# A change to a kernel

A Trainium2 kernel in raw Bass. Each change is traced through the code before it is run; then its result is given, and at the end why.

## The inputs

From the reference program:

~~~python
kernel_name = 'mk_gnn_resnorm_d4_gnn_r64_7ea0d1'
~~~

The reference program's inputs, by name, type and shape:

~~~text
x: float32 [100000, 128]
src: int32 [25000]
dst: int32 [25000]
edge_attr3_10x16: float32 [25000, 10, 16]
edge_weight: float32 [25000]
L0_gnn_W1: float32 [128, 160]
L0_gnn_b1: float32 [128]
L0_gnn_W2: float32 [128, 128]
L0_gnn_b2: float32 [128]
L1_gnn_W_self: float32 [128, 128]
L1_gnn_b_self: float32 [128]
L1_gnn_W_neigh: float32 [128, 128]
L1_gnn_b_neigh: float32 [128]
L2_gnn_w_s: float32 [128, 128]
L2_gnn_w_n: float32 [128, 128]
L3_gnn_W1: float32 [3, 128, 256]
L3_gnn_b1: float32 [256]
L3_gnn_W2: float32 [3, 256, 128]
L3_gnn_b2: float32 [128]
~~~

## The kernel

This version passes the check below. Parts that the changes do not touch are left out, as marked.

~~~python
from contextlib import ExitStack
import concourse.bass as bass
from concourse import mybir
F32 = mybir.dt.float32
F16 = mybir.dt.float16
I32 = mybir.dt.int32
U8 = mybir.dt.uint8
ALU = mybir.AluOpType
ACT = mybir.ActivationFunctionType
P = 128
NODES = 100000
EDGES = 25000
ATTR = 160
HID = 256
TILES = -(-EDGES // P)
QUADS = TILES // 4
SLOTS = TILES * P
FULL = EDGES // P
# ... lines 19 to 21 left out
PAD = 1 << 20
BINS = -(-NODES // P)
EPS = 1e-5
RING = 4
assert TILES == 4 * QUADS and QUADS % 2 == 1 and BLOCKS % 2 == 0
class Turn:
    def __init__(self, c):
        self.c, self.b, self.r = c, c & 1, c % RING
    def less(self, k):
        return Turn(self.c - k)
    def lin(self, scale, add=0):
        return scale * self.c + add
    def inside(self, n):
        return 0 <= self.c < n
class Signal:
    def __init__(self, sem, per, turns):
        self.sem, self.per, self.start, at = sem, per, {}, 0
# ... lines 39 to 41 left out
    def value(self, p, g, back=0, k=None):
        return g.less(back).lin(self.per[p], self.start[p] + (self.per[p] if k is None else k))
    def wait(self, eng, p, g, back=0, k=None):
        if g.c >= back:
            eng.wait_ge(self.sem, self.value(p, g, back, k))
class Transfer:
    def __init__(self, sems, n, turns):
        self.sems, self.n, self.start, self.end = sems, n, {}, {}
        at = [0] * len(sems)
        for p in n:
            self.start[p] = tuple(at)
            at = [a + 16 * n[p] * len(range(j, turns[p], len(sems))) for j, a in enumerate(at)]
# ... lines 54 to 56 left out
    def wait(self, eng, p, g, back=0):
        if g.c >= back:
            g = g.less(back)
            j = g.c % len(self.sems)
            eng.wait_ge(self.sems[j], self.start[p][j] + 16 * self.n[p] * (g.c // len(self.sems) + 1))
# ... lines 62 to 67 left out
def gnn_kernel(nc, x, src, dst, attr, ew, W1, b1, W2, b2, Wself, bself, Wneigh, bneigh, ws, wn, G1, gb1, G2, gb2, out):
    ctx = ExitStack()
    with ctx:
        def sb(name, shape, dt=F32):
            return ctx.enter_context(nc.sbuf_tensor(name, shape, dt))
        def sem(name):
            return ctx.enter_context(nc.semaphore(name))
# ... lines 75 to 84 left out
        def quad_of(t, g, half=0):
# ... lines 86 to 92 left out
        dst_col, ew_col, lap_w, mask, winv = (sb(n, [P, TILES]) for n in ("dst_col", "ew_col", "lap_w", "mask", "winv"))
# ... lines 94 to 98 left out
        ident, center, half_center, ones, A1, wn_c, ws_sb, wn_sb, W1Ta, W2T = (
            sb(n, [P, P]) for n in ("ident", "center", "half_center", "ones", "A1", "wn_c", "ws_sb", "wn_sb", "W1Ta", "W2T"))
# ... lines 101 to 104 left out
        c0h, b1c, b2h, gb2_row = (sb(n, [P, P]) for n in ("c0h", "b1c", "b2h", "gb2_row"))
        gb1_row = sb("gb1_row", [P, HID])
        gb1_col = sb("gb1_col", [P, 2])
# ... lines 108 to 110 left out
        xin, y0, y1, u2, x3, x3b, outb = (sb(n, [P, 2, 4, P]) for n in ("xin", "y0", "y1", "u2", "x3", "x3b", "outb"))
        yTa, yTb, yTc = (sb(n, [P, 4, P]) for n in ("yTa", "yTb", "yTc"))
        y3 = sb("y3", [P, 2, 4, P])
        hT = sb("hT", [P, 2, 4, P])
        rows, hb = sb("rows", [P, RING, 4, HID]), sb("hb", [P, 2, 4, HID])
# ... lines 116 to 122 left out
        xe, oe = (sb(n, [P, RING, 4, P]) for n in ("xe", "oe"))
        agg_a, agg_b, gb_in = x3, x3b, y0
        hTs = (hT, u2)
        pre_in = (y0, x3b)
        ps = ctx.enter_context(nc.psum_tensor("ps", [P, 8, 512], F32))
        def bank(n):
# ... lines 129 to 141 stand in the diff
        def transfer(name, at_once=2, **n):
            return Transfer([sem(f"{name}_{j}") for j in range(at_once)], n, turns)
        x_gathered = transfer("x_gathered", tgt0=4, src0=4)
        attr_in = transfer("attr_in", RING, tgt0=1)
        out_scattered = transfer("out_scattered", RING, LU=4)
        x_in = transfer("x_in", nodes=1)
        xe_in = transfer("xe_in", RING, L1=1, L2=1, T1=1, LH=1, LU=1)
        pre_arrived = transfer("pre_arrived", T2=1)
        x3_in = transfer("x3_in", LU=1)
        rows_in = transfer("rows_in", RING, L1=4, L2=4, T1=4, T2=4, LH=4, LU=4)
# ... lines 152 to 155 left out
        oe_st = transfer("oe_st", RING, L1=1, L2=1, T1=1, T2=1, LH=1)
        more_st = transfer("more_st", src0=1, T1=1, T2=1, LH=1)
        x3_st = transfer("x3_st", src0=1)
        h_st = transfer("h_st", src0=1)
        y0_made = signal("y0_made", "src0 nodes")
        x3_made = signal("x3_made", "src0 nodes")
        x3b_made = signal("x3b_made", "nodes")
        bn0, mv0, rs0, y1_made = (signal(n, "src0 nodes") for n in ("bn0", "mv0", "rs0", "y1_made"))
        u2_made, bn2, mv2, tv2, rs2 = (signal(n, "src0 nodes") for n in ("u2_made", "bn2", "mv2", "tv2", "rs2"))
        y3_made, bn3, mv3, rs3, off3_made, looked_up = (
            signal(n, "nodes") for n in ("y3_made", "bn3", "mv3", "rs3", "off3_made", "looked_up"))
        x1_made, rs1, x2_made, h_biased = (signal(n, "src0") for n in ("x1_made", "rs1", "x2_made", "h_biased"))
        same_made, ew_put, ws_turned, ws_taken, ws_max = (
# ... lines 169 to 175 stand in the diff
        out_made = signal("out_made", "tgt0 nodes L1 L2 LH LU")
        pre_added = signal("pre_added", "T2")
        y0T_kept, sd0, y1T_kept, squared, x3T_kept, sd2 = (
            signal(n, "src0 nodes") for n in ("y0T_kept", "sd0", "y1T_kept", "squared", "x3T_kept", "sd2"))
        sd1, h_kept = signal("sd1", "src0"), signal("h_kept", "src0 T2")
        sd3 = signal("sd3", "nodes")
        hidden = signal("hidden", {"nodes": 2, "T2": 1})
        softplus, ln_e = signal("softplus", {"tgt0": 3}), signal("ln_e", "tgt0")
        sd_e = signal("sd_e", "tgt0 L1 L2 LU")
# ... lines 185 to 191 stand in the diff
        summed = signal("summed", {p: 1 for p in AGG})
        turned = signal("turned", "L1 L2 T1 LU")
        lap_turned = signal("lap_turned", "T1")
        first_product = signal("first_product", "tgt0 T1 T2")
        product = signal("product", "tgt0 L1 L2 T2 LH")
        h_turned = signal("h_turned", "T2")
# ... lines 198 to 203 stand in the diff
        def skip(eng, p):
            enter(eng, p)
            leave(eng)
        def leave(eng):
# ... lines 208 to 210 left out
        def cols(t, n, dt=F32):
            v = flat(t)[:, n * TILES:(n + 1) * TILES]
            return v if dt == F32 else v.bitcast(dt)
        src_i, dst_i, nxt_i, t_i, s_i = (cols(xin, n, I32) for n in range(5))
        a_src, b_src, a_dst, b_dst, rep = (cols(y0, n) for n in range(5))
        v_tile, v_lane, src_f, nxt_f = (cols(y1, n) for n in range(4))
        s2_i, t_f, has = cols(outb, 0, I32), cols(outb, 1), cols(outb, 2)
        hot = hb[:].rearrange("p a k d -> p (a k d)").bitcast(F16)
        hot_bin = [[hot[:, (2 * b + j) * BINS:(2 * b + j + 1) * BINS] for j in range(2)] for b in range(2)]
        hot_lane = [[hot[:, 4 * BINS + (3 * b + j) * P:4 * BINS + (3 * b + j + 1) * P] for j in range(3)] for b in range(2)]
        iotas = y3[:, 0].rearrange("p k d -> p (k d)").bitcast(F16)
        iota_bin, iota_lane = iotas[:, 0:BINS], iotas[:, BINS:BINS + P]
        table = rows[:].rearrange("p a k d -> p (a k d)")[:, 0:2 * BINS].rearrange("p (n c) -> p n c", c=2)
        raw_G1 = flat(x3)[:, 0:3 * HID].rearrange("p (n d) -> p n d", n=3)
        raw_G2 = flat(x3b)[:, 0:6 * P].rearrange("p (n d) -> p n d", n=6)
        raw = yTa[:].rearrange("p k d -> p (k d)")
# ... lines 227 to 233 stand in the diff
        def _(sp):
            def load(dst_ap, src_ap):
                sp.dma_start(dst_ap, src_ap).then_inc(loaded, 16)
            def row(v):
# ... lines 238 to 247 stand in the diff
                load(raw_Wn, Wneigh)
                load(ws_sb[:, :], ws)
                load(wn_sb[:, :], wn)
                load(raw_G1, G1.rearrange("n p d -> p n d"))
                load(raw_G2, G2.rearrange("n (j p) d -> p (n j) d", p=P))
                for t, s in ((b1_col, b1), (bs_col, bself), (bn_col, bneigh)):
                    load(t[:, :], s.rearrange("(p a) -> p a", a=1))
                load(gb1_col[:, :], gb1.rearrange("(j p) -> p j", p=P))
                load(b2h[:, :], row(b2).to_broadcast([P, P]))
                load(gb2_row[:, :], row(gb2).to_broadcast([P, P]))
                load(gb1_row[:, :], row(gb1).to_broadcast([P, HID]))
# ... lines 259 to 263 left out
            sp.wait_ge(loaded, 16 * LOADS)
            sp.wait_ge(tables_st, 48)
            leave(sp)
            def edge_pass(p, state=None, store=None):
                def state_load(g):
                    if state is None or not g.inside(QUADS):
                        return
                    if p in ("L1", "T1"):
                        turned.wait(sp, p, g, back=RING)
                    if p == "L2":
                        step.wait(sp, p, g, back=RING)
                    if p == "LH":
                        out_made.wait(sp, p, g, back=RING)
                    if p == "LU":
                        step.wait(sp, p, g, back=RING, k=2)
                    sp.dma_start(xe[:, g.r], quad_of(state, g)).then_inc(xe_in.of(g), 16)
                def more_load(g):
# ... lines 281 to 285 left out
                    if p == "LU":
                        step.wait(sp, p, g, back=2, k=3)
                        sp.dma_start(gb_in[:, g.b], quad_of(state3, g)).then_inc(x3_in.of(g), 16)
                def turn(g):
# ... lines 290 to 296 left out
                    elif p == "T2":
                        near_kept.wait(sp, p, g)
# ... lines 299 to 302 left out
                    if p == "T1":
                        pre_kept.wait(sp, p, g)
                        sp.dma_start(one(h_pre, g), hb[:, g.b].rearrange("p k d -> p (k d)")).then_inc(more_st.of(g), 16)
                    if p == "T2":
                        h_kept.wait(sp, p, g)
                        sp.dma_start(quad_of(state_h, g), hb[:, g.b]).then_inc(more_st.of(g), 16)
                    if p == "LH":
                        u_kept.wait(sp, p, g)
                        sp.dma_start(quad_of(lap2, g), y1[:, g.b]).then_inc(more_st.of(g), 16)
                enter(sp, p)
                for c in range(3):
                    state_load(Turn(c))
                more_load(Turn(0))
                run_turns(QUADS, LATE[p], turn)
                if store is not None:
                    oe_st.wait_all(sp, p)
                if p in more_st.n:
                    more_st.wait_all(sp, p)
                leave(sp)
            def attr_load(g):
                if not g.inside(QUADS):
                    return
                summed.wait(sp, "tgt0", g, back=RING)
                if g.c == QUADS - 1:
                    v = attr[(QUADS - 1) * 512:FULL * P, :].rearrange("(k p) d -> p k d", p=P)
                    sp.dma_start(rows[:, g.r, 0:3, 0:ATTR], v).then_inc(attr_in.of(g), 16)
                    sp.wait_ge(zeroed, 1)
                    sp.dma_start(rows[0:REST, g.r, 3, 0:ATTR], attr[FULL * P:EDGES, :]).then_inc(tail_in, 16)
                else:
                    v = attr[0:(QUADS - 1) * 512, :].rearrange("(q k p) d -> q p k d", p=P, k=4)
                    sp.dma_start(rows[:, g.r, :, 0:ATTR], one(v, g)).then_inc(attr_in.of(g), 16)
            def dst_load(g):
                if not g.inside(QUADS):
                    return
                same_made.wait(sp, "tgt0", g, back=2)
                lo, hi = max(512 * g.c - 1, 0), min(512 * g.c + 512, EDGES)
                at = lo - (512 * g.c - 1)
# ... lines 340 to 347 stand in the diff
                out_made.wait(sp, "tgt0", g)
                sp.dma_start(quad_of(state1, g), outb[:, g.b]).then_inc(out_st.of(g), 16)
# ... lines 350 to 356 stand in the diff
            def src0_turn(g):
                for signal_, g_, t, buf, tr in ((x1_made, g, state1, outb, out_st), (x2_made, g.less(1), state2, x3b, more_st),
                                                (x3_made, g.less(2), state3, x3, x3_st), (h_kept, g.less(4), state_h, hb, h_st)):
                    if g_.inside(QUADS):
# ... lines 361 to 364 left out
            for tr in (out_st, more_st, x3_st, h_st):
# ... lines 366 to 371 left out
            def nodes_turn(g):
                x_load(g.less(-2))
                g5 = g.less(5)
# ... lines 375 to 380 left out
            x_load(Turn(0))
            x_load(Turn(1))
# ... lines 383 to 393 left out
        def _(pool):
            gp = nc.gpsimd
            gp.memset(zeros[:, :], 0.0).then_inc(pstep, 1)
# ... lines 397 to 399 left out
            gp.memset(ones[:, :], 1.0).then_inc(pstep, 1)
            for n, v in enumerate((EPS / 4, EPS, EPS * EPS, 0.5)):
                gp.memset(consts[:, n:n + 1], v)
            pool.wait_ge(pstep, 2)
            gp.affine_select(out=ident[:, :], in_=ident[:, :], compare_op=ALU.not_equal, fill=1.0, base=0,
                             pattern=[[-1, P]], channel_multiplier=1).then_inc(pstep, 1)
            gp.iota(rows_of_src[:, :], pattern=[[512, QUADS], [1, 4]], base=SLOTS, channel_multiplier=4)
            gp.iota(rows_of_lap[:, :], pattern=[[0, TILES]], base=SLOTS, channel_multiplier=1)
            gp.iota(s2_i, pattern=[[1, TILES]], base=1, channel_multiplier=0)
            gp.iota(s_i, pattern=[[0, TILES]], base=0, channel_multiplier=1)
            gp.iota(flat(u2)[:, 0:BINS].bitcast(I32), pattern=[[1, BINS]], base=0, channel_multiplier=0).then_inc(pstep, 1)
            pool.wait_ge(pstep, 4)
            gp.drain().then_inc(fixed, 1)
            leave(pool)
            def gather(p, g, table_, index, dest, at, width, arrived, waits):
                for s, back in waits:
                    s.wait(pool, p, g, back=back)
                for k in range(4):
                    c = 4 * g.c + k
                    gp.indirect_dma_start(out=dest[:, at, k, 0:width], out_offset=None, in_=table_,
# ... lines 420 to 422 left out
            def put_weights(g):
                if not g.inside(QUADS):
                    return
                summed.wait(pool, "tgt0", g, back=RING)
                gp.tensor_copy(rows[:, g.r, :, ATTR:ATTR + 1], ew_col[:, 4 * g.c:4 * g.c + 4].unsqueeze(2))\
                    .then_inc(ew_put.sem, 1)
            def tgt0_turn(g):
                if g.c == QUADS - 1:
                    summed.wait(pool, "tgt0", g, back=RING)
                    gp.memset(rows[:, g.r, 3, 0:ATTR], 0.0).then_inc(zeroed, 1)
                gather("tgt0", g, x, dst_g, xin, g.b, P, x_gathered, [(step, 2)])
                put_weights(g.less(-2))
            put_weights(Turn(0))
            put_weights(Turn(1))
            run_turns(QUADS, 0, tgt0_turn)
            leave(pool)
            def make_y0(p, g):
# ... lines 440 to 444 left out
                gp.tensor_tensor(y0[:, g.b], xin[:, g.b], all4(c0h[:, :]), ALU.add).then_inc(y0_made.sem, 1)
            def row_pass(p, n, meanwhile):
                def turn(g):
                    next_, g2, g3 = g.less(-1), g.less(2), g.less(3)
                    if next_.inside(n):
                        make_y0(p, next_)
                    if p == "nodes" and g3.inside(n):
                        x3_made.wait(pool, p, g3)
                        y3_made.wait(pool, p, g3, back=2)
                        gp.tensor_tensor(x3b[:, g3.b], x3[:, g3.b], all4(gb2_row[:, :]), ALU.add).then_inc(x3b_made.sem, 1)
                    meanwhile(g)
                    if g2.inside(n):
# ... lines 457 to 459 left out
                        for k in range(4):
                            i = gp.tensor_scalar(x3[:, g2.b, k, :], u2[:, g2.b, k, :], negm[:, g2.b, k:k + 1],
# ... lines 462 to 496 left out
            edge_pass("T2", lap1, rows_of_lap)
            edge_pass("LH", state_h, rows_of_src, HID)
            def last_turn(g):
                if g.less(-LEAD).inside(QUADS):
                    gather("LU", g.less(-LEAD), lap2, rows_of_lap, rows, g.less(-LEAD).r, P, rows_in, [(summed, RING)])
                g = g.less(LATE["LU"])
                if not g.inside(QUADS):
                    return
                out_made.wait(pool, "LU", g)
                for k in range(4):
                    c = 4 * g.c + k
                    gp.indirect_dma_start(out=out, in_=oe[:, g.r, k, :], in_offset=None, bounds_check=NODES - 1,
# ... lines 509 to 512 left out
            enter(pool, "LU")
            for c in range(LEAD):
                gather("LU", Turn(c), lap2, rows_of_lap, rows, c, P, rows_in, [])
            run_turns(QUADS, LATE["LU"], last_turn)
            out_scattered.wait_all(pool, "LU")
        @block.vector
        def _(dve):
            v = nc.vector
            links = [0]
            def link(i):
# ... lines 523 to 537 stand in the diff
            link(v.tensor_copy(iota_lane, flat(u2)[:, 0:P].bitcast(I32)))
            v.tensor_tensor(mask[:, :], src_f, dst_col[:, :], ALU.not_equal)
            link(v.tensor_tensor(rep, dst_col[:, :], nxt_f, ALU.not_equal))
            v.tensor_tensor(v_tile, v_tile, rep, ALU.mult)
            v.tensor_tensor(v_lane, v_lane, rep, ALU.mult)
            link(v.tensor_scalar(t_f, rep, -float(PAD), float(PAD), ALU.mult, ALU.add))
            v.tensor_tensor(out_row[:, :], t_f, dst_col[:, :], ALU.add)
            for ids, a, b in ((src_i, a_src, b_src), (dst_i, a_dst, b_dst)):
# ... lines 546 to 549 left out
            v.tensor_scalar(src_g[:, :], src_f, float(NODES - 1), None, ALU.min)
            link(v.tensor_scalar(dst_g[:, :], dst_col[:, :], float(NODES - 1), None, ALU.min))
            for j, ids in enumerate((src_g, dst_g)):
                v.tensor_scalar(t_i, ids[:, :], 7, None, ALU.logical_shift_right)
                link(v.tensor_scalar(s_i, ids[:, :], P - 1, None, ALU.bitwise_and))
                link(v.scalar_tensor_tensor(look_idx[:, :, j], s_i, float(BINS), t_i, ALU.mult, ALU.add))
            v.drain().then_inc(vstep, 1)
            def one_hot(g):
# ... lines 558 to 561 left out
                v.tensor_scalar(bin_s, iota_bin, a_src[:, c], None, ALU.is_equal)
                v.tensor_scalar(bin_d, iota_bin, a_dst[:, c], None, ALU.is_equal)
                v.tensor_scalar(lane_s, iota_lane, b_src[:, c], mask[:, c], ALU.is_equal, ALU.mult)
                v.tensor_scalar(lane_t, iota_lane, b_dst[:, c], v_tile[:, c], ALU.is_equal, ALU.mult)
# ... lines 566 to 571 stand in the diff
            v.tensor_copy(Gm1[:, :], raw_G1[:, 1, :])
            v.tensor_scalar(G2x2[:, :], raw_G1[:, 2, :], 2.0, None, ALU.mult)
            v.tensor_tensor(V02[:, :, :], raw_G2[:, 0:2, :], raw_G2[:, 4:6, :], ALU.subtract)
            v.tensor_copy(V12[:, :, 0:P], raw_G2[:, 2:4, :])
            v.tensor_scalar(V12[:, :, P:HID], raw_G2[:, 4:6, :], 2.0, None, ALU.mult)
            link(v.tensor_tensor(bs_col[:, :], bs_col[:, :], bn_col[:, :], ALU.add))
            v.tensor_scalar(bcol, ones[:, :], bs_col[:, :], None, ALU.mult)
            v.tensor_scalar(b2h[:, :], b2h[:, :], 0.5, None, ALU.mult)
            dve.wait_ge(astep, 1)
            link(v.scalar_tensor_tensor(sp_col[:, :], b1_col[:, :], 0.0, sp_col[:, :], ALU.max, ALU.add))
            v.tensor_scalar(spb, ones[:, :], sp_col[:, :], None, ALU.mult)
            dve.wait_ge(tstep, 2)
            v.tensor_copy(W1Ta[:, :], bank(6)[:, 0, :])
            v.tensor_copy(W1Tb[0:32, :], ps[0:32, 6, P:2 * P])
            v.tensor_copy(W2T[:, :], bank(6)[:, 2, :])
            v.scalar_tensor_tensor(Bm, bank(6)[:, 3, :], 0.5, ident[:, :], ALU.mult, ALU.add).then_inc(vstep, 1)
            dve.wait_ge(tstep, 3)
            v.tensor_copy(BtC, bank(7)[:, 0, :]).then_inc(vstep, 1)
            v.tensor_copy(wn_c[:, :], bank(7)[:, 1, :])
            v.tensor_copy(b1c[:, :], bank(7)[:, 2, :])
            link(v.scalar_tensor_tensor(c0h[:, :], bank(7)[:, 3, :], 0.5, b2h[:, :], ALU.mult, ALU.add))
            dve.wait_ge(tstep, 4)
            v.tensor_copy(A1[:, :], bank(6)[:, 0, :])
            for lo, n, bk in ((0, 512, 0), (512, BINS - 512, 1)):
                v.tensor_copy(table[:, lo:lo + n, 1], ps[:, 4 + bk, 0:n])
                v.tensor_scalar(flat(x3)[:, lo:lo + n], ps[:, bk, 0:n], 1.0, None, ALU.max)
# ... lines 598 to 608 left out
            def edge_pass(p):
                two = carried.per[p] == 2
                def mark_same(g):
                    if not g.inside(QUADS):
                        return
                    if g.c == QUADS - 1:
                        same_made.wait(dve, p, g, back=2)
                        v.memset(dst_in[:, g.b, 1 + EDGES - 512 * g.c:513], PAD).then_inc(padded, 1)
# ... lines 617 to 620 left out
                def carry(g):
                    summed.wait(dve, p, g)
                    if p in ("L1", "L2", "LH"):
                        product.wait(dve, p, g, back=2)
                    elif p == "LU":
                        turned.wait(dve, p, g, back=2)
                    else:
                        first_product.wait(dve, p, g, back=2)
# ... lines 629 to 646 left out
                def norm(g):
# ... lines 648 to 655 left out
                    else:
                        (out_scattered if p == "LU" else oe_st).wait(dve, p, g, back=RING)
# ... lines 658 to 662 left out
                def stepped(i, g, k):
                    i.then_inc(step.sem, 1)
                    step.wait(dve, p, g, k=k)
                def turn(g):
                    g1 = g.less(1)
                    if p == "tgt0" and g1.inside(QUADS):
                        first_product.wait(dve, p, g1)
                        softplus_made.wait(dve, p, g1, back=1)
                        v.tensor_scalar(hT[:, 1], bank(5), b1_col[:, :], 0.0, ALU.add, ALU.max).then_inc(softplus_in.sem, 1)
                        ws_turned.wait(dve, p, g1)
                        ws_max.wait(dve, p, g1, back=1)
                        v.tensor_scalar(tmpv[:, 0, :], ps[:, 4, 0:4], 1.0, None, ALU.max).then_inc(ws_taken.sem, 1)
                    if g.inside(QUADS):
                        carry(g)
                    if p == "T2" and g.inside(QUADS):
                        first_product.wait(dve, p, g)
                        pre_arrived.wait(dve, p, g)
                        h_turned.wait(dve, p, g, back=2)
                        v.tensor_tensor(flat(hTs[g.b]), ps[:, 6:8, :].rearrange("p n c -> p (n c)"), flat(pre_in[g.b]), ALU.add)\
                            .then_inc(pre_added.sem, 1)
                    if p == "tgt0" and g1.inside(QUADS):
                        ws_taken.wait(dve, p, g1)
                        v.reciprocal(winv[:, 4 * g1.c:4 * g1.c + 4], tmpv[:, 0, :]).then_inc(ws_max.sem, 1)
                    if g.less(LATE[p]).inside(QUADS):
                        finish(g.less(LATE[p]))
                    if p == "tgt0":
                        mark_same(g.less(-1))
                    if p == "tgt0" and g1.inside(QUADS):
                        softplus_in.wait(dve, p, g1)
                        softplus.wait(dve, p, g1, k=3)
                        product.wait(dve, p, g1, back=1)
                        v.tensor_tensor(yTa[:, :, :], hT[:, 0], hT[:, 1], ALU.add).then_inc(softplus_made.sem, 1)
                    if bn_e.per.get(p) and g.less(LATE[p]).inside(QUADS):
                        norm(g.less(LATE[p]))
                def finish(g):
                    if p == "tgt0":
                        product.wait(dve, p, g)
                        stepped(v.scalar_tensor_tensor(y3[:, 0], bank(6), 0.5, all4(b2h[:, :]), ALU.mult, ALU.add), g, 1)
                        x_gathered.wait(dve, p, g)
# ... lines 702 to 714 stand in the diff
                        stepped(v.scalar_tensor_tensor(y1[:, g.b], bank(5), 0.0, xe[:, g.r], ALU.max, ALU.add), g, 1)
                        moments(g)
                    elif p == "LU":
                        x3_in.wait(dve, p, g)
                        stepped(v.tensor_tensor(gb_in[:, g.b], gb_in[:, g.b], all4(gb2_row[:, :]), ALU.add), g, 1)
                        xe_in.wait(dve, p, g)
                        stepped(v.tensor_tensor(gb_in[:, g.b], gb_in[:, g.b], xe[:, g.r], ALU.add), g, 2)
                        turned.wait(dve, p, g)
                        stepped(v.tensor_tensor(y1[:, g.b], bank(4), gb_in[:, g.b], ALU.add), g, 3)
                        moments(g)
                    elif p == "LH":
                        product.wait(dve, p, g)
                        xe_in.wait(dve, p, g)
                        oe_st.wait(dve, p, g, back=RING)
                        v.tensor_tensor(oe[:, g.r], bank(6), xe[:, g.r], ALU.add).then_inc(out_made.sem, 1)
                enter(dve, p)
                if p == "tgt0":
                    mark_same(Turn(0))
                run_turns(QUADS, LATE[p], turn)
# ... lines 734 to 743 left out
            def row_pass(p, n):
                nodes = p == "nodes"
                def turn(g):
# ... lines 747 to 794 left out
                    if i4:
# ... lines 796 to 798 left out
                        v.tensor_tensor(y3[:, g4.b], bank(7), x3b[:, g4.b], ALU.add).then_inc(y3_made.sem, 1)
# ... lines 800 to 811 left out
                    if i1:
# ... lines 813 to 815 left out
                        v.scalar_tensor_tensor(tmpv[:, g1.b, :], ssum[:, g1.b, :], EPS / P, mv[:, 1, g1.b, :, 1],
                                               ALU.mult, ALU.add).then_inc(tv2.sem, 1)
                        if not nodes:
# ... lines 819 to 821 left out
                            more_st.wait(dve, p, g1, back=2)
# ... lines 823 to 825 left out
                    if i3 and not nodes:
                        h_made.wait(dve, p, g3)
                        h_st.wait(dve, p, g3, back=2)
                        v.tensor_tensor(hb[:, g3.b], wide(5), all4(gb1_row[:, :]), ALU.add).then_inc(h_biased.sem, 1)
# ... lines 830 to 855 left out
        def _(act):
            a = nc.scalar
            act.wait_ge(fixed, 1)
            act.wait_ge(loaded, 16 * LOADS)
# ... lines 860 to 863 left out
            a.activation(sp_col[:, :], sp_col[:, :], ACT.Ln, scale=0.5, bias=HALF).then_inc(astep, 1)
# ... lines 865 to 867 left out
            def keep(p, g, kept, made, free, out_ap, bk):
# ... lines 869 to 871 left out
                a.activation(out_ap, bank(bk), ACT.Copy).then_inc(kept.sem, 1)
            def root(p, g, s, made, out_ap, in_ap, bias, scale=1.0):
                made.wait(act, p, g)
                a.activation(out_ap, in_ap, ACT.Sqrt, scale=scale, bias=bias).then_inc(s.sem, 1)
            def edge_pass(p, weight=None):
                width = HID if p == "LH" else P
                def weigh(g):
                    if weight is None or not g.inside(QUADS):
                        return
                    rows_in.wait(act, p, g)
                    for k in range(4):
                        c = 4 * g.c + k
                        i = a.activation(rows[:, g.r, k, 0:width], rows[:, g.r, k, 0:width], ACT.Copy, scale=weight[:, c:c + 1])
                    i.then_inc(weighed.sem, 1)
                def softplus_of(g):
                    softplus_in.wait(act, p, g)
                    softplus_made.wait(act, p, g, back=1)
                    a.activation(hT[:, 0], bank(5), ACT.Abs, bias=b1_col[:, :]).then_inc(softplus.sem, 1)
# ... lines 890 to 892 left out
                    a.activation(hT[:, 0], hT[:, 0], ACT.Ln, scale=0.5, bias=HALF).then_inc(softplus.sem, 1)
                def root_of(g):
                    mv_e.wait(act, p, g)
                    a.activation(sd[:, 0, g.b, :], mv[:, 0, g.b, :, 1], ACT.Ln, bias=EPS4).then_inc(ln_e.sem, 1)
                    ln_e.wait(act, p, g)
                    out_made.wait(act, p, g, back=2)
# ... lines 899 to 905 stand in the diff
                            softplus_of(g1)
                        if g2.inside(QUADS):
                            root_of(g2)
# ... lines 909 to 914 stand in the diff
                        a.activation(oe[:, g1.r], bank(5), ACT.Copy).then_inc(near_kept.sem, 1)
                        h_turned.wait(act, p, g1)
                        more_st.wait(act, p, g1, back=2)
# ... lines 918 to 928 stand in the diff
                        oe_st.wait(act, p, g1, back=RING)
                        for k in range(4):
                            i = a.activation(oe[:, g1.r, k, :], y1[:, g1.b, k, :], ACT.Copy, scale=rs[:, 0, g1.b, k:k + 1])
                        i.then_inc(out_made.sem, 1)
                def take(g):
                    if p in ("L1", "L2"):
                        keep(p, g, turned_kept, turned, [(product, 1)], yTa[:, :, :], 4)
                    if p == "T1":
                        keep(p, g, turned_kept, turned, [(first_product, 1)], yTa[:, :, :], 4)
# ... lines 938 to 949 stand in the diff
                    if p == "LH":
                        product.wait(act, p, g)
                        more_st.wait(act, p, g, back=2)
                        a.activation(y1[:, g.b], bank(7), ACT.Copy).then_inc(u_kept.sem, 1)
# ... lines 954 to 956 left out
                weigh(Turn(0))
                weigh(Turn(1))
                run_turns(QUADS, LATE[p], turn)
                leave(act)
            edge_pass("tgt0")
            def row_pass(p, n):
                nodes = p == "nodes"
                def turn(g):
                    g1, g2, g3, g4, g5 = (g.less(k) for k in (1, 2, 3, 4, 5))
                    if g.inside(n):
                        keep(p, g, y0T_kept, y0_turned, [(p1_made, 1)], yTa[:, :, :], 0)
# ... lines 968 to 983 left out
                    if g1.inside(n):
# ... lines 985 to 990 left out
                        if not nodes:
                            squared.wait(act, p, g1)
                            a.activation(sd[:, 1, g1.b, :], ssum[:, g1.b, :], ACT.Sqrt, scale=1.0 / P, bias=EPS1)\
                                .then_inc(sd1.sem, 1)
                    if g4.inside(n) and not nodes:
                        h_biased.wait(act, p, g4)
                        a.activation(hb[:, g4.b], hb[:, g4.b], ACT.Relu).then_inc(h_kept.sem, 1)
                    if nodes and g5.inside(n):
                        off3_made.wait(act, p, g5)
                        out_st.wait(act, p, g5, back=2)
                        for k in range(4):
                            i = a.activation(outb[:, g5.b, k, :], y3[:, g5.b, k, :], ACT.Identity,
                                             bias=off3[:, g5.b, k:k + 1], scale=rs[:, 3, g5.b, k:k + 1])
# ... lines 1004 to 1010 left out
            edge_pass("L1", ew_col)
            edge_pass("L2")
            for p in ("T1", "T2", "LH", "LU"):
                edge_pass(p, lap_w)
        @block.tensor
# ... lines 1016 to 1022 stand in the diff
                (bin_s, bin_d), (lane_s, lane_t, lane_l) = hot_bin[g.b], hot_lane[g.b]
                for bk, lanes, bins in ((0, lane_s, bin_s), (2, lane_t, bin_d), (4, lane_l, bin_d)):
                    for j, (lo, n) in enumerate(((0, 512), (512, BINS - 512))):
                        i = t.matmul(ps[:, bk + j, 0:n], lanes, bins[:, lo:lo + n], start=first, stop=last)
                i.then_inc(counted, 1)
# ... lines 1028 to 1033 stand in the diff
            t.transpose(bank(6)[:, 3, :], raw_Ws, ident[:, :]).then_inc(tstep, 1)
            pe.wait_ge(vstep, V_WEIGHTS)
            t.matmul(bank(7)[:, 0, :], Bm, center[:, :], start=True, stop=True)
            t.matmul(bank(7)[:, 1, :], raw_Wn, half_center[:, :], start=True, stop=True)
            t.matmul(bank(7)[:, 2, :], bcol, half_center[:, :], start=True, stop=True)
# ... lines 1039 to 1042 left out
            def turn4(p, g, s, source, bk):
                for k in range(4):
                    i = t.transpose(bank(bk)[:, k, :], source[:, k, :], ident[:, :])
                i.then_inc(s.sem, 1)
            def edge_pass(p):
                def sums(g):
                    if not g.inside(QUADS):
                        return
                    if p == "tgt0":
                        attr_in.wait(pe, p, g)
                        ew_put.wait(pe, p, g)
                        if g.c == QUADS - 1:
                            pe.wait_ge(zeroed, 1)
                            pe.wait_ge(tail_in, 16)
                    else:
                        (rows_in if p == "L2" else weighed).wait(pe, p, g)
                    carried.wait(pe, p, g, back=2)
                    for k in range(4):
                        i = t.transpose(bank(g.b)[:, k, :], rows[:, g.r, k, 0:P], ident[:, :])
                        if p == "tgt0":
                            i = t.transpose(ps[0:33, 2 + g.b, k * P:(k + 1) * P], rows[:, g.r, k, P:ATTR + 1], ident[:, :])
                        if p == "LH":
                            i = t.transpose(bank(2 + g.b)[:, k, :], rows[:, g.r, k, P:HID], ident[:, :])
                    i.then_inc(summed.sem, 1)
                def first(g):
                    q = [agg_a[:, g.b, k, :] for k in range(4)]
                    carried.wait(pe, p, g)
                    if p == "tgt0":
                        softplus.wait(pe, p, g, back=1, k=1)
                        t.matmul(ps[:, 5, :], W1Ta[:, :], agg_a[:, g.b].rearrange("p k d -> p (k d)"), start=True, stop=False)
                        t.matmul(ps[:, 5, :], W1Tb[:, :], agg_b[0:33, g.b].rearrange("p k d -> p (k d)"),
                                 start=False, stop=True).then_inc(first_product.sem, 1)
                        ws_taken.wait(pe, p, g, back=1)
                        for k in range(4):
# ... lines 1077 to 1088 stand in the diff
                        step.wait(pe, p, g, back=1)
                        for k in range(4):
                            t.matmul(bank(5)[:, k, :], yTa[:, k, :], ws_sb[:, :], start=True, stop=False)
                            i = t.matmul(bank(5)[:, k, :], q[k], wn_sb[:, :], start=False, stop=True)
                        i.then_inc(product.sem, 1)
# ... lines 1094 to 1104 stand in the diff
                        step.wait(pe, p, g, back=1)
                        turn4(p, g, turned, agg_a[:, g.b], 4)
                    if p == "T2":
                        pre_added.wait(pe, p, g, back=1)
                        for j in range(2):
                            i = t.matmul(ps[:, 6 + j, :], G2x2[:, j * P:(j + 1) * P], agg_a[:, g.b].rearrange("p k d -> p (k d)"),
                                         start=True, stop=True)
                        i.then_inc(first_product.sem, 1)
                    if p == "LH":
# ... lines 1114 to 1120 left out
                        i.then_inc(product.sem, 1)
                def second(g):
                    if p == "tgt0":
                        softplus_made.wait(pe, p, g)
                        step.wait(pe, p, g, back=1, k=1)
                        for k in range(4):
                            i = t.matmul(bank(6)[:, k, :], yTa[:, k, :], W2T[:, :], start=True, stop=True)
                        i.then_inc(product.sem, 1)
                    if p == "T2":
                        hidden.wait(pe, p, g)
                        near_kept.wait(pe, p, g, back=1)
# ... lines 1132 to 1134 left out
                        i.then_inc(product.sem, 1)
# ... lines 1136 to 1230 left out
~~~

## The check

Each version is built for the chip and then run in the instruction-level simulator with its race detector on. The run must end, and the outputs must be finite and agree with the reference within bounds. A version can fail by a data race, a semaphore race, a deadlock, NaN or inf, wrong values, a read of memory that it has not written, or a refusal by the build. The simulator fills memory that was never written with NaN and refuses most reads of bytes that still belong to an earlier tile.

## Change 1, to the kernel above

~~~diff
--- before.py
+++ after.py
@@ -129,13 +129,15 @@
             return ps[:, n, :].rearrange("p (k d) -> p k d", k=4)
         def wide(n):
             return ps[:, n:n + 2, :].rearrange("p n (k d) -> p (n k) d", d=HID)
+        SELF, NEIGH = (5, 3), (7, 6)
+        HALVES = ((6, 7), (3, 5))
         def all4(row):
             return row.unsqueeze(1).to_broadcast([P, 4, row.shape[1]])
         turns = {"tgt0": QUADS, "src0": QUADS, "nodes": BLOCKS, "index": 0, "L1": QUADS, "L2": QUADS, "T1": QUADS,
                  "T2": QUADS, "LH": QUADS, "LU": QUADS}
         PASSES = list(turns)
         AGG = ["tgt0", "L1", "L2", "T1", "T2", "LH", "LU"]
-        LATE = {"tgt0": 2, "L1": 1, "L2": 1, "T1": 0, "T2": 1, "LH": 1, "LU": 1}
+        LATE = {"tgt0": 2, "L1": 1, "L2": 1, "T1": 1, "T2": 1, "LH": 1, "LU": 1}
         def signal(name, per):
             per = per if isinstance(per, dict) else {p: 1 for p in per.split()}
             return Signal(sem(name), per, turns)
@@ -169,7 +171,7 @@
             signal(n, "tgt0") for n in ("same_made", "ew_put", "ws_turned", "ws_taken", "ws_max"))
         weighed = signal("weighed", "L1 T1 T2 LH LU")
         carried = signal("carried", {p: 2 if p in ("tgt0", "LH") else 1 for p in AGG})
-        step = signal("step", {"tgt0": 2, "L1": 1, "L2": 1, "LU": 3})
+        step = signal("step", {"tgt0": 2, "L1": 2, "L2": 1, "LU": 3})
         softplus_in, softplus_made = signal("softplus_in", "tgt0"), signal("softplus_made", "tgt0")
         bn_e, mv_e = signal("bn_e", "tgt0 L1 L2 LU"), signal("mv_e", "tgt0 L1 L2 LU")
         rs_e = signal("rs_e", "L1 L2 LU")
@@ -185,7 +187,7 @@
         turned_kept = signal("turned_kept", "L1 L2 T1")
         u_kept = signal("u_kept", "LH")
         lap_kept, pre_kept = signal("lap_kept", "T1"), signal("pre_kept", "T1")
-        near_kept, self_kept = signal("near_kept", "T2"), signal("self_kept", "L1")
+        near_kept = signal("near_kept", "T2")
         y0_turned, p1_made, y1_turned, p2_made, x3_turned, h_made = (
             signal(n, "src0 nodes") for n in ("y0_turned", "p1_made", "y1_turned", "p2_made", "x3_turned", "h_made"))
         p3_made = signal("p3_made", "nodes")
@@ -198,6 +200,7 @@
         loaded, pads, zeroed, tables_st, fixed, vstep, tstep, astep, pstep, alink, dlink, roots_in, hots, counted = (
             sem(n) for n in ("loaded", "pads", "zeroed", "tables_st", "fixed", "vstep", "tstep", "astep", "pstep",
                              "alink", "dlink", "roots_in", "hots", "counted"))
+        edges_in, as_float, listed, lanes_made = (sem(n) for n in ("edges_in", "as_float", "listed", "lanes_made"))
         seam, padded = sem("seam"), sem("padded")
         def enter(eng, p):
             eng.wait_ge(seam, 5 * (PASSES.index(p) + 1))
@@ -227,7 +230,10 @@
         raw_W1, raw_W2, raw_Ws = raw[:, 0:ATTR], raw[:, ATTR:ATTR + P], raw[:, ATTR + P:ATTR + 2 * P]
         raw_Wn, Bm, BtC, bcol = (yTb[:, n, :] for n in range(4))
         spb, = (yTc[:, n, :] for n in range(1))
-        LOADS = 23
+        wide_rows = rows[:].rearrange("p a k d -> p (a k d)")
+        staged, staged_f = (wide_rows[:, n * 1024:(n + 1) * 1024].rearrange("p (a j d) -> p a j d", a=4, j=2) for n in range(2))
+        lists = [ps[:, 6 + a // 2, (a % 2) * TILES:(a % 2 + 1) * TILES] for a in range(4)]
+        LOADS, EDGE_LOADS = 15, 12
         V_COLS, V_WEIGHTS, V_BTC, V_TABLE = 1, 2, 3, 4
         block = ctx.enter_context(nc.Block())
         @block.sync
@@ -238,10 +244,12 @@
                 return v.rearrange("(a n) -> a n", a=1)
             with nc.allow_non_contiguous_dma("edge lists with an edge per partition; columns of biases"):
                 sp.wait_ge(pads, 1)
-                for t, s, n in ((src_i, src, EDGES), (dst_i, dst, EDGES), (nxt_i, dst[1:EDGES], EDGES - 1),
-                                (ew_col, ew, EDGES)):
-                    load(t[:, 0:FULL], s[0:FULL * P].rearrange("(t p) -> p t", p=P))
-                    load(t[0:n - FULL * P, FULL:TILES], s[FULL * P:n].rearrange("(p t) -> p t", t=1))
+                for a, v, n in ((0, src, EDGES), (1, dst, EDGES), (2, dst[1:EDGES], EDGES - 1), (3, ew, EDGES)):
+                    v = v.bitcast(F32) if a < 3 else v
+                    for part, at, rows_, wide_ in ((0, 0, P, P), (1, P * P, FULL - P, P), (1, FULL * P, 1, n - FULL * P)):
+                        p0 = FULL - P if rows_ == 1 else 0
+                        sp.dma_start(staged[p0:p0 + rows_, a, part, 0:wide_],
+                                     v[at:at + rows_ * wide_].rearrange("(t p) -> t p", p=wide_)).then_inc(edges_in, 16)
                 load(raw_W1, W1)
                 load(raw_W2, W2)
                 load(raw_Ws, Wself)
@@ -340,8 +348,8 @@
                 sp.dma_start(dst_in[:, g.b, at:at + hi - lo], row(dst[lo:hi]).to_broadcast([P, hi - lo]))\
                     .then_inc(dst_arrived.of(g), 16)
             def tgt0_turn(g):
+                attr_load(g.less(-3))
                 dst_load(g.less(-2))
-                attr_load(g.less(-1))
                 g = g.less(LATE["tgt0"])
                 if not g.inside(QUADS):
                     return
@@ -350,7 +358,8 @@
             enter(sp, "tgt0")
             dst_load(Turn(0))
             dst_load(Turn(1))
-            attr_load(Turn(0))
+            for c in range(3):
+                attr_load(Turn(c))
             run_turns(QUADS, LATE["tgt0"], tgt0_turn)
             out_st.wait_all(sp, "tgt0")
             leave(sp)
@@ -523,15 +532,20 @@
                 links[0] += 1
                 i.then_inc(dlink, 1)
                 dve.wait_ge(dlink, links[0])
-            for t in (src_i, dst_i, nxt_i):
-                v.memset(t, PAD)
-            v.memset(ew_col[:, :], 0.0)
+            v.memset(staged[:, 0:3, :, :].bitcast(I32), PAD)
+            v.memset(staged[:, 3, :, :], 0.0)
             v.memset(dst_in[:, 0, 0:1], -1).then_inc(pads, 1)
             dve.wait_ge(fixed, 1)
-            dve.wait_ge(loaded, 16 * LOADS)
-            v.tensor_copy(src_f, src_i)
-            v.tensor_copy(dst_col[:, :], dst_i)
-            v.tensor_copy(nxt_f, nxt_i)
+            dve.wait_ge(edges_in, 16 * EDGE_LOADS)
+            v.tensor_copy(staged_f[:, 0:3, :, :], staged[:, 0:3, :, :].bitcast(I32))
+            v.tensor_copy(staged_f[:, 3, :, :], staged[:, 3, :, :]).then_inc(as_float, 1)
+            dve.wait_ge(listed, 1)
+            v.tensor_copy(src_f, lists[0])
+            v.tensor_copy(src_i, lists[0])
+            v.tensor_copy(dst_col[:, :], lists[1])
+            v.tensor_copy(dst_i, lists[1])
+            v.tensor_copy(nxt_f, lists[2])
+            v.tensor_copy(ew_col[:, :], lists[3])
             v.tensor_copy(v_tile, s2_i)
             v.tensor_copy(v_lane, s_i)
             v.tensor_copy(iota_bin, flat(u2)[:, 0:BINS].bitcast(I32))
@@ -566,6 +580,7 @@
                 v.tensor_scalar(lane_l, iota_lane, b_dst[:, c], v_lane[:, c], ALU.is_equal, ALU.mult)\
                     .then_inc(hots, 1)
             run_turns(TILES, 0, one_hot)
+            dve.wait_ge(loaded, 16 * LOADS)
             v.tensor_scalar(center[:, :], ident[:, :], 1.0, -1.0 / P, ALU.mult, ALU.add)
             v.tensor_scalar(half_center[:, :], ident[:, :], 0.5, -0.5 / P, ALU.mult, ALU.add)
             v.tensor_tensor(G02[:, :], raw_G1[:, 0, :], raw_G1[:, 2, :], ALU.subtract)
@@ -702,13 +717,15 @@
                         stepped(v.tensor_tensor(y1[:, g.b], y3[:, 0], xin[:, g.b], ALU.add), g, 2)
                         moments(g)
                     elif p == "L1":
-                        self_kept.wait(dve, p, g)
+                        own, near = SELF[g.b], NEIGH[g.b]
+                        product.wait(dve, p, g)
+                        stepped(v.tensor_tensor(y3[:, 0], bank(own), all4(b1c[:, :]), ALU.add), g, 1)
                         out_made.wait(dve, p, g, back=2)
                         for k in range(4):
                             c = 4 * g.c + k
-                            i = v.scalar_tensor_tensor(y1[:, g.b, k, :], bank(7)[:, k, :], winv[:, c:c + 1], y3[:, g.b, k, :],
+                            i = v.scalar_tensor_tensor(y1[:, g.b, k, :], bank(near)[:, k, :], winv[:, c:c + 1], y3[:, 0, k, :],
                                                        ALU.mult, ALU.add)
-                        stepped(i, g, 1)
+                        stepped(i, g, 2)
                         moments(g)
                     elif p == "L2":
                         product.wait(dve, p, g)
@@ -899,7 +916,7 @@
                     a.activation(rs[:, 0, g.b, :], sd[:, 0, g.b, :], ACT.Exp, scale=-0.5).then_inc(sd_e.sem, 1)
                 def turn(g):
                     g1, g2 = g.less(1), g.less(2)
-                    if p not in ("L1", "LU"):
+                    if p not in ("T1", "LU"):
                         weigh(g.less(-2))
                     if p == "tgt0":
                         if g1.inside(QUADS):
@@ -909,6 +926,15 @@
                         return
                     if g.inside(QUADS):
                         take(g)
+                    if p == "T1":
+                        weigh(g.less(-2))
+                    if p == "T1" and g1.inside(QUADS):
+                        first_product.wait(act, p, g1)
+                        more_st.wait(act, p, g1, back=2)
+                        half = hb[:, g1.b].rearrange("p k d -> p (k d)").rearrange("p (j c) -> p j c", j=2)
+                        for j in range(2):
+                            i = a.activation(half[:, j, :], ps[:, HALVES[g1.b][j], :], ACT.Identity, bias=gb1_col[:, j:j + 1])
+                        i.then_inc(pre_kept.sem, 1)
                     if p == "T2" and g1.inside(QUADS):
                         product.wait(act, p, g1)
                         oe_st.wait(act, p, g1, back=RING)
@@ -918,11 +944,7 @@
                         a.activation(hb[:, g1.b], wide(2), ACT.Copy).then_inc(h_kept.sem, 1)
                     if p in sd_e.per and g1.inside(QUADS):
                         root(p, g1, sd_e, mv_e, sd[:, 0, g1.b, :], mv[:, 0, g1.b, :, 1], EPS1)
-                    if p == "L1" and g.inside(QUADS):
-                        product.wait(act, p, g)
-                        step.wait(act, p, g, back=2)
-                        a.activation(y3[:, g.b], bank(5), ACT.Copy).then_inc(self_kept.sem, 1)
-                    if p in ("L1", "LU"):
+                    if p == "LU":
                         weigh(g.less(-2))
                     if p == "L1" and g1.inside(QUADS):
                         rs_e.wait(act, p, g1)
@@ -938,12 +960,6 @@
                         lap_turned.wait(act, p, g)
                         oe_st.wait(act, p, g, back=RING)
                         a.activation(oe[:, g.r], bank(2), ACT.Copy).then_inc(lap_kept.sem, 1)
-                        first_product.wait(act, p, g)
-                        more_st.wait(act, p, g, back=2)
-                        half = hb[:, g.b].rearrange("p k d -> p (k d)").rearrange("p (j c) -> p j c", j=2)
-                        for j in range(2):
-                            i = a.activation(half[:, j, :], ps[:, 6 + j, :], ACT.Identity, bias=gb1_col[:, j:j + 1])
-                        i.then_inc(pre_kept.sem, 1)
                     if p == "T2":
                         pre_added.wait(act, p, g)
                         a.activation(flat(hTs[g.b]), flat(hTs[g.b]), ACT.Relu).then_inc(hidden.sem, 1)
@@ -1016,7 +1032,11 @@
         def _(pe):
             t = nc.tensor
             pe.wait_ge(fixed, 1)
-            pe.wait_ge(loaded, 16 * LOADS)
+            pe.wait_ge(as_float, 1)
+            for a in range(4):
+                t.transpose(lists[a][:, 0:P], staged_f[:, a, 0, :], ident[:, :])
+                i = t.transpose(lists[a][:, P:TILES], staged_f[0:TILES - P, a, 1, :], ident[0:TILES - P, 0:TILES - P])
+            i.then_inc(listed, 1)
             def count_tile(g):
                 first, last = (g.c == c for c in (0, TILES - 1))
                 pe.wait_ge(hots, g.lin(1, 1))
@@ -1028,6 +1048,7 @@
             pe.wait_ge(vstep, V_COLS)
             run_turns(TILES, 0, count_tile)
             t.drain().then_inc(tstep, 1)
+            pe.wait_ge(loaded, 16 * LOADS)
             t.transpose(bank(6)[:, 0, :], raw_W1[:, 0:P], ident[:, :])
             t.transpose(ps[0:32, 6, P:2 * P], raw_W1[:, P:ATTR], ident[:, :])
             t.transpose(bank(6)[:, 2, :], raw_W2, ident[:, :])
@@ -1077,12 +1098,12 @@
                             i = t.matmul(ps[:, 4, k:k + 1], agg_b[32:33, g.b, k, :], ones[32:33, 0:1], start=True, stop=True)
                         i.then_inc(ws_turned.sem, 1)
                     if p == "L1":
+                        own, near = SELF[g.b], NEIGH[g.b]
                         turned_kept.wait(pe, p, g)
-                        step.wait(pe, p, g, back=1)
-                        t.matmul(ps[:, 5, :], ones[0:1, :], b1c[0:1, :].unsqueeze(1).to_broadcast([1, 4, P]), start=True, stop=False)
-                        for k in range(4):
-                            t.matmul(bank(5)[:, k, :], yTa[:, k, :], A1[:, :], start=False, stop=k == 3)
-                            i = t.matmul(bank(7)[:, k, :], q[k], wn_c[:, :], start=True, stop=True)
+                        step.wait(pe, p, g, back=2)
+                        for k in range(4):
+                            t.matmul(bank(own)[:, k, :], yTa[:, k, :], A1[:, :], start=True, stop=True)
+                            i = t.matmul(bank(near)[:, k, :], q[k], wn_c[:, :], start=True, stop=True)
                         i.then_inc(product.sem, 1)
                     if p == "L2":
                         turned_kept.wait(pe, p, g)
@@ -1094,11 +1115,11 @@
                     if p == "T1":
                         lap_kept.wait(pe, p, g, back=1)
                         turn4(p, g, lap_turned, agg_a[:, g.b], 2)
-                        pre_kept.wait(pe, p, g, back=1)
+                        pre_kept.wait(pe, p, g, back=2)
                         turned_kept.wait(pe, p, g)
                         for j in range(2):
                             for n, (w, r) in enumerate(((Gm1, agg_a[:, g.b]), (G02, yTa[:, :, :]))):
-                                i = t.matmul(ps[:, 6 + j, :], w[:, j * P:(j + 1) * P], r.rearrange("p k d -> p (k d)"),
+                                i = t.matmul(ps[:, HALVES[g.b][j], :], w[:, j * P:(j + 1) * P], r.rearrange("p k d -> p (k d)"),
                                              start=n == 0, stop=n == 1)
                         i.then_inc(first_product.sem, 1)
                     if p == "LU":
~~~

### Trace

**1. The diff, hunk by hunk.**
- `SELF`, `NEIGH`, `HALVES` name PSUM bank pairs; `LATE["T1"]` goes from 0 to 1.
- `step` for L1 goes to 2; `self_kept` goes away; four semaphores are added.
- `staged`, `staged_f` are floats 0:1024 and 1024:2048 of `rows`; `lists` are four 196-column slices in banks 6 and 7; `LOADS` is 15, `EDGE_LOADS` 12.
- SP: edge lists load with a tile per partition into `staged`, on `edges_in`.
- SP, tgt0: `attr_load` runs three turns ahead and before `dst_load`; three are preloaded.
- DVE: memsets and converts `staged`, then copies `lists` into the columns; its `loaded` wait moves later.
- DVE, L1: bias added from the own bank into `y3[:, 0]`, then the scaled near bank.
- ACT: T1's `pre_kept` work moves one turn later; L1's copy goes.
- PE: transposes to `lists`; L1 and T1 alternate banks.

**2. Constants.** `TILES` = 196, `FULL` = 195, `QUADS` = 49, so the last quad is 48. The loads left on `loaded` are W1, W2, Ws, Wn, ws, wn, G1, G2, three columns, gb1_col, b2h, gb2_row, gb1_row: 15. The edge loads are 4 lists times 3 parts: 12. Both agree.

**3. Are the staged parts complete and in bounds?** Part 0 fills partitions 0..127 with edges 0..16383. Part 1 fills partitions 0..66 with edges 16384..24959. The last piece goes to partition 67, 40 wide, or 39 for `dst[1:EDGES]`. The memset of `staged` covers the padding, and `sp.wait_ge(pads, 1)` orders it first. The second transpose reads partitions 0..67 (`TILES - P` = 68) against `ident[0:68, 0:68]` and gives 68 columns. So all 196 columns of every list are written.

**4. Do `lists` collide in PSUM?** Two lists use 392 of 512 words per bank, banks 6 and 7. DVE reads after `dve.wait_ge(listed, 1)`. PE writes banks 6 and 7 again only after `pe.wait_ge(vstep, V_COLS)`, and DVE's `v.drain().then_inc(vstep, 1)` stands after the copies. The counts use banks 0 to 5. `table` overwrites `rows` only after `tstep` 4, long after PE's reads of `staged_f`. Matmul completions come in program order by the Trainium skill's TensorE page, so `listed` on the last transpose covers all eight. This part closes.

**5. Who reads loaded data before the moved waits?** DVE's `center` and the `raw_G1` work come after its new `loaded` wait. PE's `raw_W1` transposes come after PE's. ACT keeps its own wait. `ew_col` is now a DVE copy; the printed consumers, such as `put_weights`, are beyond the seam.

**6. tgt0 on SP: ordinary turns.** At turn c SP runs `attr_load(c+3)`, then `dst_load(c+2)`, then the store of quad c-2. `attr_load` waits `summed.wait(sp, "tgt0", g, back=RING)`, that is `summed` of c-1. At c = 0 there is no wait. At c = 10 it is `summed` of 9, which needs attr 9 (issued at turn 6), `ew_put` 9 and `carried` 7. DVE's `carry` 7 comes in its turn 7, for which destinations up to 8 suffice, and `dst_load(8)` ran at SP turn 6. No cycle arises in a middle trip.

**7. tgt0 on SP: the last attributes.** `attr_load` with `g.c == QUADS - 1` also does `sp.wait_ge(zeroed, 1)`, which blocks SP. Quad 48 is now reached at turn 45; before, it was turn 47. At turn 45 the order is `attr_load(48)`, then `dst_load(47)`. So while SP waits on `zeroed`, `dst_load(47)` and `dst_load(48)` are unissued. Can Pool reach `zeroed` without them?

**8. Pool's side.** `zeroed` is raised in `tgt0_turn` only at `g.c == QUADS - 1`, turn 48. Pool must first finish turn 47, whose gather has `[(step, 2)]`: all of `step` for quad 45, value 2*46 = 92 counted from the pass's start. Only DVE's `finish(45)` makes that, by its two `stepped` calls. With `LATE["tgt0"]` = 2, `finish(45)` runs in DVE turn 47.

**9. DVE's side.** Turn 46 ends with `mark_same(g.less(-1))`, which is quad 47 and reads `dst_in[:, 1]` filled by `dst_load(47)`. The lines of `mark_same` holding the `dst_arrived` wait are left out, and so are parts of `carry`. Yet `dst_arrived` exists only for these loads, and the same-destination mask must precede `carry(47)`. `carry(47)` stands in turn 47 before `finish(g.less(LATE[p]))`. Whether the wait sits in `mark_same` at turn 46 or in `carry` at turn 47, DVE stops before `finish(45)`.

**10. Closing the loop.** SP waits for `zeroed`; Pool turn 48 follows the gather of 47; that follows `step` of 45; DVE needs destinations of 47; those are queued behind SP's own wait. Could `zeroed` already be set? It is incremented once, at the printed memset, and nowhere earlier in the printed code. In the code before the change, SP met this wait at turn 47, when `dst_load(48)` had been issued at turn 46, so DVE turn 47 could run and free Pool. The reversal of the calls and the deeper prefetch remove that. No alternative issue order exists: SP's queue runs its waits in order.

**11. L1.** Quad g uses banks (5,7) or (3,6); `step.wait(pe, p, g, back=2)` waits for both steps of g-2, so a bank is reused only after DVE read it. `sums` uses banks 0 and 1, `turned` bank 4. `y3[:, 0]` is written and read by DVE with `stepped` waiting between, and its next write follows the earlier reads, whose completion `stepped(i, g, 2)` awaited. Banks close.

**12. T1.** `HALVES` alternates (6,7) and (3,5), against bank 2 for `lap_turned` and 4 for `turned`. `pre_kept.wait(pe, p, g, back=2)` frees the pair. ACT writes `hb[:, g1.b]` after `more_st` back 2, and `LATE` of 1 gives the last quad its extra turn. SP's T1 store waits on `pre_kept`. This closes on the printed lines.

**13. Weighing.** Setup, L1 and T1 trace clean. The tail of tgt0, the first pass, holds a cycle SP, Pool, DVE, SP that does not depend on timing. The one hidden line is where DVE waits for its destinations, and either place leaves the cycle closed. The forecast is a hang before quad 47 is carried.

Verdict before the run: it deadlocks (chance of passing: 4 in 100).

### Result

The version deadlocked.

~~~text
DeadlockException: Deadlock detected!
simulate(): machine quiescent with 6 timeline(s) still parked — deadlock:
  Core 0: SP waits for PL, PL waits for DVE, DVE waits for SP.
  Core 0: SP is stuck at I-362 (DMACopy, kernel.py:338): zeroed (Sem211) is 0 and must be >= 1. PL I-3798 (Memset, kernel.py:441) would add 1, but comes 8 instructions after I-3786, where PL is stuck.
  Core 0: PL is stuck at I-3786 (RegisterMove, just before kernel.py:428): step (Sem170) is 90 and must be >= 92. DVE I-17035 (TensorScalarPtr, kernel.py:715) would add 1, but comes 17 instructions after I-17007, where DVE is stuck; 301 more instructions would add to it.
  Core 0: DVE is stuck at I-17007 (TensorTensor, kernel.py:634): dst_arrived_1 (Sem126) is 368 and must be >= 384. SP I-364 (DMACopy, kernel.py:348) would add 16, but comes 1 instruction after I-362, where SP is stuck.
  Core 0: PE is stuck at I-50774 (EventSemaphore, just before kernel.py:1148): softplus_made (Sem172) is 45 and must be >= 46. DVE I-17011 (TensorTensor, kernel.py:709) would add 1, but comes 2 instructions after I-17007, where DVE is stuck; 3 more instructions would add to it.
  Core 0: ACT is stuck at I-37550 (EventSemaphore, just before kernel.py:906): softplus_in (Sem171) is 46 and must be >= 47. DVE I-17020 (TensorScalarPtr, kernel.py:686) would add 1, but comes 9 instructions after I-17007, where DVE is stuck; 2 more instructions would add to it.
~~~

## Trying a fix

Steps 7 to 10 found this. SP sits at `zeroed` 0 of 1, Pool at `step` 90 of 92 for quad 45, DVE at `dst_arrived_1` 368 of 384, the load of quad 47. Swapping the two calls suffices and keeps the three-turn lead of `attr_load`.

~~~diff
--- before.py
+++ after.py
@@ -349,6 +349,6 @@
                     .then_inc(dst_arrived.of(g), 16)
             def tgt0_turn(g):
+                dst_load(g.less(-2))
                 attr_load(g.less(-3))
-                dst_load(g.less(-2))
                 g = g.less(LATE["tgt0"])
                 if not g.inside(QUADS):
~~~

At turn 45 `dst_load(47)` now precedes the `zeroed` wait. DVE turn 47 reaches `finish(45)` before `mark_same` of quad 48, so `step` gets to 92 and Pool to its memset. The new order adds only `same_made` of quad 45, set in DVE turn 44. SP still withholds the store of quad 43, which DVE likely needs in `norm(45)`, after those steps. L1 and T1 have not run yet and remain the main risk. Chance of passing: 86 in 100.

The patched version passed the check.

The pass confirms that the order of the two calls, at a lead of three turns, was the fault, and that L1 and T1 end and the outputs are inside the bounds; the patched version was not run on a chip. The patch cures the cycle and keeps the three-turn lead. It gives up only having `attr_load` first. SP still waits for `zeroed` at turn 45, holding back the store of quad 43; that `norm(45)` needs this store rests on left-out lines.

## Why change 1 failed

The rule comes from the code: one queue meets its waits in order, so a wait must not stand ahead of work that its signaller needs, directly or through other engines, before it can signal. What protected these lines before the change was that `attr_load` of the last quad came at turn 47, with every `dst_load` already issued.

A chip would hang too: the Trainium skill's page on debugging hangs names an unsatisfiable set of semaphore waits as a usual cause.

The trace in hindsight. The forecast of a deadlock was right, and by the real cause. Steps 7 to 10 decided it.

Step 9 is false in "Turn 46 ends with `mark_same(g.less(-1))`": the add into `yTa` that raises `softplus_made` for quad 45, and `norm`, still follow. The message shows the add, 2 instructions after I-17007.

Step 9 left the place of the `dst_arrived` wait open, as its lines are left out. The message settles it: `mark_same`, turn 46. The clean L1 and T1 traces of steps 11 and 12 were not reached by the first run; the patched version ran both passes and passed.

To carry over. When a load that also waits for another engine's one-time signal is issued further ahead or moved before another load on the same queue, check at its last turn whether the signaller can get there without the loads now queued behind that wait.
